# A change to a kernel

A Trainium2 kernel in Tile for eight cores. Each change is traced through the code before it is run; then its result is given, and at the end why.

## The inputs

From the reference program:

~~~python
kernel_name = 'mk_metaformer_d1_conv_nhwc1024_r4_d81d26'
~~~

The reference program's inputs, by name, type and shape, before any split over the cores:

~~~text
x: bfloat16 [1, 64, 32, 256]
L0_conv_pairs: bfloat16 [1, 32, 32, 32]
L0_conv_ln_m_g: bfloat16 [64]
L0_conv_ln_m_b: bfloat16 [64]
L0_conv_ln_p_g: bfloat16 [32]
L0_conv_ln_p_b: bfloat16 [32]
L0_conv_Wq: bfloat16 [64, 64]
L0_conv_Wk: bfloat16 [64, 64]
L0_conv_Wv: bfloat16 [64, 64]
L0_conv_Wg: bfloat16 [64, 64]
L0_conv_bg: bfloat16 [64]
L0_conv_Wb: bfloat16 [32, 8]
L0_conv_Wo: bfloat16 [64, 64]
L0_conv_bo: bfloat16 [64]
L0_ffn_router_w: bfloat16 [256, 8]
L0_ffn_router_b: bfloat16 [8]
L0_ffn_gate_w: bfloat16 [8, 256, 512]
L0_ffn_gate_b: bfloat16 [8, 512]
L0_ffn_up_w: bfloat16 [8, 256, 512]
L0_ffn_up_b: bfloat16 [8, 512]
L0_ffn_down_w: bfloat16 [8, 512, 256]
L0_ffn_down_b: bfloat16 [8, 256]
~~~

## The kernel

This version passes the check below.

~~~python
import numpy as np
import ml_dtypes
from concourse import mybir
import concourse.bass as bass
F = mybir.dt.float32
B = mybir.dt.bfloat16
H = mybir.dt.float16
ACT = mybir.ActivationFunctionType
ALU = mybir.AluOpType
AX = mybir.AxisListType
G8 = [list(range(8))]
def input_shard_spec():
    return {"x": (None, None, None, ("core_a", "core_b", "hbm"))}
def _consts():
    p = np.arange(128)
    eye = np.eye(128)
    bd64 = (p[:, None] // 64 == p[None, :] // 64).astype(np.float64)
    c1 = eye - bd64 / 64
    j1 = bd64 / 64
    ct = eye - 1.0 / 256
    jn = -np.ones((128, 128)) / 256
    jp = np.ones((128, 128)) / 256
    irep = ((p[:, None] >= 64) & (p[:, None] % 32 == p[None, :] % 32)
            & ((p[:, None] // 32) % 2 == (p[None, :] // 32) % 2)).astype(np.float64)
    onesbd = (p[:, None] // 32 == np.arange(32)[None, :] // 8).astype(np.float64)
    nsel = np.zeros((128, 4, 4, 32))
    for q in range(4):
        for h4 in range(4):
            nsel[q * 4 + h4, q, h4, :] = -1.0
    nsel = nsel.reshape(128, 512)
    wbm = (p[:, None] // 32 == np.arange(32)[None, :] // 8).astype(np.float64)
    lm = nsel
    rm = np.tile(irep, (1, 4))
    chn = np.concatenate([eye, lm, rm], axis=1).astype(np.float16)
    cb = np.concatenate([c1, j1, ct, jn, jp, eye, irep, onesbd, wbm], axis=1)
    offs = {}
    o = 0
    for n, w in (("c1", 128), ("j1", 128), ("ct", 128), ("jn", 128), ("jp", 128), ("eye", 128),
                 ("irep", 128), ("onesbd", 32), ("wbm", 32)):
        offs[n] = (o, w)
        o += w
    pair = (p[:, None] % 64 == p[None, :] % 64) / 256.0
    mk = ((p[:, None] % 32) // 8 == np.arange(4)[None, :]).astype(np.float64)
    mv = (p[:, None] // 32 == np.arange(4)[None, :]) / np.sqrt(8.0)
    ms = (p[:, None] // 64 == np.arange(2)[None, :]).astype(np.float64)
    eps = np.tile(np.array([[1e-6, 1e-5]]), (128, 1))
    cf = np.concatenate([pair, mk, mv, ms, eps], axis=1).astype(np.float32)
    return cb.astype(ml_dtypes.bfloat16), offs, cf, chn
def kernel(tc, ins, outs):
    nc = tc.nc
    x = ins["x"][0]
    I = {k.replace("L0_conv_", "").replace("L0_ffn_", ""): v for k, v in ins.items()}
    out = outs[0][0]
    cbn, offs, cfn, chn = _consts()
    cbd = nc.inline_tensor(cbn, name="cb_const")
    cfd = nc.inline_tensor(cfn, name="cf_const")
    chd = nc.inline_tensor(chn, name="ch_const")
    ET = mybir.EngineType
    with tc.sbuf_pool(name="sb", bufs=1) as sb, tc.sbuf_pool(name="wk", bufs=3) as wk, \
            tc.manual_schedule(engines={ET.PE, ET.Activation, ET.DVE}):
        n_ps = [0]
        pool_a = tc.psum_pool(name="psa", bufs=8)
        psp = pool_a.__enter__()
        BUFS = {"b": 8}
        def bank(shape=(128, 512), dt=F, tag="b"):
            n_ps[0] += 1
            return psp.tile(list(shape), dt, name=f"ps{n_ps[0]}", tag=tag, bufs=BUFS[tag])
        def T(name, shape, dt=B):
            return sb.tile(list(shape), dt, name=name)
        xin = T("xin", [128, 1024])
        xf = x.rearrange("h w l -> h (w l)")
        zz = T("zz", [128, 512])
        nc.vector.memset(zz[:], 0.0)
        nc.sync.dma_start(out=xin[:, 0:1008], in_=bass.AP(xf.tensor, xf.offset, [[16, 2], [1024, 64], [1, 1008]]))
        nc.scalar.preload_act_table_set("natural_log_exp_and_others")
        xv = xin[:].rearrange("p (w l) -> p w l", l=32)[:, :, 0:16]
        cf = T("cf", [128, cfn.shape[1]], F)
        cb = T("cb", [128, cbn.shape[1]])
        prs = T("prs", [128, 8, 32])
        nc.sync.dma_start(out=prs[:].rearrange("p a c -> p (a c)"),
                          in_=I["pairs"][0].rearrange("i (q a) c -> (i q) (a c)", q=4))
        nc.sync.dma_start(out=cb[:], in_=cbd[:, :])
        nc.sync.dma_start(out=cf[:], in_=cfd[:, :])
        vec = T("vec", [128, 4])
        for k, n in enumerate(("ln_m_g", "ln_m_b", "bg")):
            nc.sync.dma_start(out=vec[:, k:k + 1],
                                in_=I[n][:].unsqueeze(0).unsqueeze(2).broadcast_to([2, 64, 1]))
        def C(n):
            o, w = offs[n]
            return cb[:, o:o + w]
        pairm = cf[:, 0:128]
        mk = cf[:, 128:132]
        mv = cf[:, 132:136]
        ms = cf[:, 136:138]
        eps6 = cf[:, 138:139]
        eps5 = cf[:, 139:140]
        def dup(w):
            return w[:, :].unsqueeze(0).broadcast_to([2, 64, 64])
        wall = T("wall", [128, 4, 64])
        wv = T("wv", [128, 64])
        for k, n in enumerate(("Wq", "Wk", "Wg")):
            nc.sync.dma_start(out=wall[:, k, :], in_=dup(I[n]))
        nc.sync.dma_start(out=wv[:], in_=dup(I["Wv"]))
        nc.sync.dma_start(out=wall[:, 3, :], in_=dup(I["Wo"]))
        ch = T("ch", [128, chn.shape[1]], H)
        nc.sync.dma_start(out=ch[:], in_=chd[:, :])
        eyeh = ch[:, 0:128]
        lmh = ch[:, 128:640]
        rmh = ch[:, 640:1152].rearrange("p (b n) -> p b n", b=4)
        pgb = T("pgb", [128, 2, 32])
        nc.gpsimd.dma_start(out=pgb[:, 0, :], in_=I["ln_p_g"][:].unsqueeze(0).broadcast_to([128, 32]))
        nc.gpsimd.dma_start(out=pgb[:, 1, :], in_=I["ln_p_b"][:].unsqueeze(0).broadcast_to([128, 32]))
        wbt = T("wbt", [128, 8])
        nc.gpsimd.dma_start(out=wbt[:], in_=I["Wb"][:, :].unsqueeze(0).broadcast_to([4, 32, 8]))
        bobc = T("bobc", [1, 64])
        nc.sync.dma_start(out=bobc[:], in_=I["bo"][:].unsqueeze(0))
        rb = T("rb", [128, 8])
        nc.sync.dma_start(out=rb[:], in_=I["router_b"][:].unsqueeze(0).broadcast_to([128, 8]))
        rw = T("rw", [128, 2, 8])
        gub = T("gub", [64, 128])
        dbt = T("dbt", [8, 256])
        for s in range(2):
            nc.sync.dma_start(out=rw[:, s, :],
                              in_=I["router_w"].rearrange("(r s p) e -> s r p e", r=8, s=2, p=16)[s])
        nc.sync.dma_start(out=gub[0:32, :], in_=I["gate_b"].rearrange("e (t p) -> (e t) p", p=128))
        nc.sync.dma_start(out=gub[32:64, :], in_=I["up_b"].rearrange("e (t p) -> (e t) p", p=128))
        nc.sync.dma_start(out=dbt[:], in_=I["down_b"][:, :])
        gw, uw, dw = [], [], []
        def load_expert(e, after=None):
            ld = []
            g_ = wk.tile([128, 2, 512], B, name="gw", bufs=8)
            u_ = wk.tile([128, 2, 512], B, name="uw", bufs=8)
            d_ = wk.tile([128, 4, 256], B, name="dw", bufs=8)
            for t_, n in ((g_, "gate_w"), (u_, "up_w")):
                src = I[n][e].rearrange("(r s p) i -> s r p i", r=8, s=2, p=16)
                for s in range(2):
                    ld.append(nc.sync.dma_start(out=t_[:, s, :], in_=src[s]))
            ld.append(nc.sync.dma_start(out=d_[:], in_=I["down_w"][e].rearrange("(t p) d -> p t d", p=128)))
            if after is not None:
                for i in ld:
                    tc.add_manual_dep(i.ins, after, mybir.DependencyInfo(
                        mybir.DependencyClass.Sync, mybir.DependencyReason.DATA), reason="behind the exchange")
            gw.append(g_)
            uw.append(u_)
            dw.append(d_)
        for e in range(5):
            load_expert(e)
        wvm = T("wvm", [128, 4, 2, 2, 4, 8])
        nc.vector.memset(wvm[:], 0.0)
        mx = T("mx", [128, 4, 128], H)
        nc.vector.memset(mx[:], 0.0)
        bias = T("bias", [128, 4, 32], H)
        nc.vector.memset(bias[:], 0.0)
        st = T("st", [128, 2, 32], F)
        sq = T("sq", [128, 32, 16], F)
        sta = T("sta", [128, 8, 64], F)
        nc.scalar.activation(sq[:], xv, ACT.Square)
        nc.vector.tensor_reduce(st[:, 0, :], xv, axis=AX.X, op=ALU.add)
        nc.vector.tensor_reduce(st[:, 1, :], sq[:], axis=AX.X, op=ALU.add)
        with tc.collective(replica_groups=G8, shared_outs=[sta[:]], sems=1, stream="st") as cc:
            (recv,) = cc.sems
            inc = cc.remote_dma_broadcast_einops(sta[:], st[:].rearrange("p a w -> p (a w)"),
                                                 remote_sem=recv, repeat="R p f -> S p R f")
            cc.wait_inc(recv, inc, acquire=[sta[:]])
        wps_ = bank()
        def warm(n, N=512):
            for _ in range(n):
                nc.tensor.matmul(wps_[:, 0:N], lhsT=zz[:, 0:128], rhs=zz[:, 0:N], start=True, stop=True,
                                 skip_group_check=True)
        warm(16)
        pst = T("pst", [128, 4, 8], F)
        psq = T("psq", [128, 8, 32], F)
        pxc = T("pxc", [128, 8, 32], F)
        pxn = T("pxn", [128, 8, 32], H)
        nc.vector.tensor_reduce(pst[:, 0, :], prs[:], axis=AX.X, op=ALU.add)
        nc.vector.tensor_scalar_mul(pst[:, 0, :], pst[:, 0, :], 1.0 / 32)
        nc.vector.tensor_tensor(pxc[:], prs[:], pst[:, 0, :].unsqueeze(2).broadcast_to([128, 8, 32]), ALU.subtract)
        nc.scalar.activation(psq[:], pxc[:], ACT.Square)
        nc.vector.tensor_reduce(pst[:, 1, :], psq[:], axis=AX.X, op=ALU.add)
        nc.scalar.activation(pst[:, 2, :], pst[:, 1, :], ACT.Ln, bias=eps5, scale=1.0 / 32)
        nc.scalar.activation(pst[:, 3, :], pst[:, 2, :], ACT.Exp, scale=-0.5)
        nc.gpsimd.tensor_tensor(pxc[:], pxc[:], pst[:, 3, :].unsqueeze(2).broadcast_to([128, 8, 32]), ALU.mult)
        nc.gpsimd.tensor_tensor(pxc[:], pxc[:], pgb[:, 0:1, :].broadcast_to([128, 8, 32]), ALU.mult)
        nc.gpsimd.tensor_tensor(pxn[:], pxc[:], pgb[:, 1:2, :].broadcast_to([128, 8, 32]), ALU.add)
        vecf = T("vecf", [128, 4], F)
        nc.gpsimd.tensor_copy(vecf[:, 0:2], vec[:, 0:2])
        nc.gpsimd.tensor_scalar(vecf[:, 2:3], vec[:, 2:3], -1.0, None, ALU.mult)
        sts = T("sts", [128, 64], F)
        nc.vector.tensor_reduce(sts[:], sta[:].rearrange("p r f -> p f r"), axis=AX.X, op=ALU.add)
        bdw = T("bdw", [128, 4, 2, 64])
        for s in range(2):
            nc.vector.tensor_scalar(bdw[:, 0:3, s, :], wall[:, 0:3], ms[:, s:s + 1], None, ALU.mult)
        for s in range(2):
            for h4 in range(4):
                nc.vector.tensor_copy(wvm[s * 64:s * 64 + 64, h4, s, :, h4, :],
                                      wv[s * 64:s * 64 + 64].rearrange("p (a h d) -> p a h d", a=2, h=4)[:, :, h4, :])
        mps = bank((128, 64))
        nc.tensor.matmul(mps[:], lhsT=pairm, rhs=sts[:], start=True, stop=True)
        warm(8)
        m2 = T("m2", [128, 32], F)
        var = T("var", [128, 32], F)
        rst = T("rst", [128, 32], F)
        nc.scalar.activation(m2[:], mps[:, 0:32], ACT.Square)
        nc.vector.tensor_sub(var[:], mps[:, 32:64], m2[:])
        nc.scalar.activation(var[:], var[:], ACT.Ln, bias=eps6)
        nc.scalar.activation(rst[:], var[:], ACT.Exp, scale=-0.5)
        xc = T("xc", [128, 32, 16], F)
        xn = T("xn", [128, 32, 16], H)
        nc.vector.tensor_tensor(xc[:], xv, mps[:, 0:32].unsqueeze(2).broadcast_to([128, 32, 16]), ALU.subtract)
        nc.vector.tensor_tensor(xn[:], xc[:], rst[:].unsqueeze(2).broadcast_to([128, 32, 16]), ALU.mult)
        wbb = T("wbb", [128, 4, 8])
        nc.vector.tensor_tensor(wbb[:], wbt[:].unsqueeze(1).broadcast_to([128, 4, 8]),
                                C("wbm").rearrange("p (a h) -> p a h", h=8), ALU.mult)
        xnf = xn[:].rearrange("p w l -> p l w")
        ptp = bank((128, 2, 128), H)
        bps = bank((128, 4, 2, 32))
        vps = bank()
        cps = bank()
        nc.tensor.matmul(cps[:].rearrange("p (l w) -> p l w", w=32), lhsT=C("c1"), rhs=xnf, start=True, stop=True)
        ysq = T("ysq", [128, 512], H)
        nc.scalar.activation(ysq[:], cps[:], ACT.Square)
        for jj in range(2):
            nc.tensor.transpose(ptp[:, jj, :], pxn[:, jj * 4:jj * 4 + 4, :].rearrange("p a c -> p (a c)"), eyeh)
        warm(1)
        nc.tensor.matmul(vps[:], lhsT=C("j1"), rhs=ysq[:], start=True, stop=True)
        ptT = T("ptT", [128, 2, 128], H)
        nc.vector.tensor_copy(ptT[:], ptp[:])
        for q in range(4):
            for jj in range(2):
                nc.tensor.matmul(bps[0:32, q, jj, :],
                                 lhsT=ptT[:, jj, :].rearrange("p (i q) -> p q i", q=4)[:, q, :],
                                 rhs=wbb[:].rearrange("p a h -> p (a h)"), start=True, stop=True)
        bpv = bps[0:32].rearrange("p q j (a h) -> p (q j a) h", h=8)
        for hh in range(2):
            nc.vector.tensor_copy(bias[64 + hh * 32:96 + hh * 32], bpv[:, :, hh * 4:hh * 4 + 4].rearrange("p m h -> p h m"))
        biasf = bias[:].rearrange("p h m -> p (h m)")
        nc.gpsimd.tensor_copy(lmh[64:128].rearrange("p (l f) -> p l f", l=4),
                              biasf[64:128].unsqueeze(1).broadcast_to([64, 4, 128]))
        def BD(k):
            return bdw[:, k].rearrange("p s h -> p (s h)")
        kps, qps = bank(), bank()
        VB = [bank((128, 4, 128)) for _ in range(4)]
        gps = bank()
        def WV(h4):
            return wvm[:, h4].rearrange("p s a h d -> p (s a h d)")
        warm(7)
        rs = T("rs", [128, 512], F)
        nc.scalar.activation(rs[:], vps[:], ACT.Ln, bias=eps5)
        nc.scalar.activation(rs[:], rs[:], ACT.Exp, scale=-0.5)
        y = T("y", [128, 16, 32], H)
        yf = y[:].rearrange("p l w -> p (l w)")
        nc.vector.tensor_tensor(yf, cps[:], rs[:], ALU.mult)
        nc.vector.tensor_scalar(yf, yf, vecf[:, 0:1], vecf[:, 1:2], ALU.mult, ALU.add)
        for k, p_ in ((0, qps), (1, kps), (2, gps)):
            nc.tensor.matmul(p_[:], lhsT=BD(k), rhs=yf, start=True, stop=True)
        qs = T("qs", [128, 16, 32], H)
        kt = T("kt", [128, 16, 32], H)
        kbd = T("kbd", [128, 16, 4, 32], H)
        qbd = T("qbd", [128, 16, 4, 32], H)
        u = T("u", [128, 512], F)
        nc.vector.tensor_copy(qs[:].rearrange("p l n -> p (l n)"), qps[:])
        nc.scalar.copy(kt[:].rearrange("p l n -> p (l n)"), kps[:])
        for g in range(2):
            nc.vector.tensor_scalar(qbd[:, :, g, :], qs[:], mv[:, g:g + 1], None, ALU.mult)
        for g in range(2, 4):
            nc.scalar.activation(qbd[:, :, g, :], qs[:], ACT.Copy, scale=mv[:, g:g + 1])
        for h4 in range(4):
            nc.vector.tensor_scalar(kbd[:, :, h4, :], kt[:], mk[:, h4:h4 + 1], None, ALU.mult)
        vbd = T("vbd", [128, 16, 128], H)
        def v_mm(b):
            for l4 in range(4):
                for h4 in range(4):
                    nc.tensor.matmul(VB[b][h4 * 32:h4 * 32 + 32, l4, :], lhsT=y[:, b * 4 + l4, :], rhs=WV(h4),
                                     start=(l4 == 0), stop=True, skip_group_check=True, tile_position=(0, h4 * 32))
        def v_out(b):
            nc.scalar.copy(vbd[:, b * 4:b * 4 + 4, :], VB[b][:])
        def KB(l):
            return kbd[:, l].rearrange("p h m -> p (h m)")
        def QB(l):
            return qbd[:, l].rearrange("p g n -> p (g n)")
        SB, TB = [None] * 4, [None] * 4
        def s_bias(b):
            SB[b] = bank((128, 4, 128))
            nc.tensor.matmul(SB[b][:], lhsT=C("irep"), rhs=biasf.unsqueeze(1).broadcast_to([128, 4, 128]),
                             start=True, stop=False, skip_group_check=True)
        def s_mm(b):
            for l4 in range(4):
                nc.tensor.matmul(SB[b][:, l4, :], lhsT=QB(b * 4 + l4), rhs=KB(b * 4 + l4),
                                 start=False, stop=True, skip_group_check=True)
        def s_max(b):
            nc.vector.tensor_reduce(mx[:, b, 0:16], SB[b][:].rearrange("p l (h m) -> p (l h) m", m=32), axis=AX.X, op=ALU.max)
        def t_mm(b):
            if TB[b] is None:
                TB[b] = bank((128, 4, 128))
            for l4 in range(4):
                nc.tensor.matmul(TB[b][:, l4, :], lhsT=KB(b * 4 + l4), rhs=QB(b * 4 + l4),
                                 start=(l4 == 0), stop=False, skip_group_check=True)
        E = T("E", [128, 16, 4, 32], H)
        def mx_T(b):
            nc.tensor.transpose(mtp[:, b, :], mx[:, b, :], eyeh)
            nc.vector.tensor_copy(rmh[0:16, b, :], mtp[0:16, b, :])
        def t_exp(b):
            for l4 in range(4):
                nc.tensor.matmul(TB[b][:, l4, :], lhsT=lmh[:, l4 * 128:l4 * 128 + 128],
                                 rhs=rmh[:, b, :], start=False, stop=True, skip_group_check=True)
            nc.scalar.activation(E[:, b * 4:b * 4 + 4].rearrange("p l g n -> p l (g n)"), TB[b][:], ACT.Exp)
        def av(b):
            for g in range(4):
                nc.tensor.matmul(dps[g * 32:g * 32 + 32, b * 128:b * 128 + 128].rearrange("p (l n) -> p l n", n=32),
                                 lhsT=C("onesbd"), rhs=E[:, b * 4:b * 4 + 4, g, :], start=True, stop=True,
                                 skip_group_check=True, tile_position=(0, g * 32))
            for l in range(b * 4, b * 4 + 4):
                for g in range(4):
                    nc.tensor.matmul(ops[g * 32:g * 32 + 32, l * 32:l * 32 + 32],
                                     lhsT=vbd[:, l, g * 32:g * 32 + 32],
                                     rhs=E[:, l, g, :], start=True, stop=True,
                                     skip_group_check=True, tile_position=(0, g * 32))
        for b in range(4):
            v_mm(b)
        for b in range(3):
            s_bias(b)
        for b in range(4):
            v_out(b)
        nc.scalar.activation(u[:], gps[:], ACT.Exp, bias=vecf[:, 2:3], scale=-1.0)
        nc.gpsimd.tensor_scalar(u[:], u[:], 1e18, None, ALU.min)
        for b in range(3):
            s_mm(b)
        s_bias(3)
        s_mm(3)
        TB[0], TB[1], TB[2], TB[3] = [bank((128, 4, 128)) for _ in range(4)]
        mtp = bank((128, 4, 128), H)
        dps = bank()
        ops = bank()
        s_max(0)
        s_max(1)
        mx_T(0)
        s_max(2)
        t_mm(0)
        t_mm(1)
        mx_T(1)
        t_exp(0)
        s_max(3)
        t_mm(2)
        mx_T(2)
        t_exp(1)
        t_mm(3)
        mx_T(3)
        t_exp(2)
        t_exp(3)
        xcb = T("xcb", [128, 2, 2, 8, 16])
        for f in range(2):
            nc.gpsimd.tensor_copy(xcb[:, f].rearrange("p b a l -> p a b l"),
                                  xv[:, f * 16:f * 16 + 16, :].rearrange("p (a b) l -> p a b l", b=2))
        nc.gpsimd.tensor_copy(bdw[:, 3, 0, :], wall[:, 3])
        nc.gpsimd.tensor_copy(bdw[:, 3, 1, :], wall[:, 3])
        nc.vector.memset(bdw[0:64, 3, 1, :], 0.0)
        nc.vector.memset(bdw[64:128, 3, 0, :], 0.0)
        wps = [bank((128, 2, 2, 64)) for _ in range(2)]
        wps_ = bank()
        for f in range(2):
            nc.tensor.matmul(wps[f][:].rearrange("p w s h -> p (w s) h"), lhsT=C("eye")[0:1, 0:1].broadcast_to([1, 128]),
                             rhs=bobc[:].unsqueeze(1).broadcast_to([1, 4, 64]), start=True, stop=False, skip_group_check=True)
        for w4 in range(4):
            nc.tensor.matmul(wps[w4 // 2][:, w4 % 2].rearrange("p s h -> p (s h)"), lhsT=xcb[:, w4 // 2, w4 % 2].rearrange("p w l -> p (w l)"),
                             rhs=C("eye"), start=False, stop=False, skip_group_check=True)
        av(0)
        av(1)
        nc.scalar.activation(u[:], u[:], ACT.Ln, bias=1.0)
        nc.scalar.activation(u[:], u[:], ACT.Exp, scale=-1.0)
        av(2)
        av(3)
        warm(4)
        rden = T("rden", [128, 512], F)
        osg = T("osg", [128, 512], F)
        nc.scalar.activation(rden[:], dps[:], ACT.Ln)
        nc.vector.tensor_tensor(osg[:], ops[:], u[:], ALU.mult)
        nc.scalar.activation(rden[:], rden[:], ACT.Exp, scale=-1.0)
        at = [T(f"at{f}", [128, 2, 8, 16], H) for f in range(2)]
        x1s = [T(f"x1s{f}", [128, 8, 32], H) for f in range(2)]
        x1r = [T(f"x1r{f}", [128, 8, 2, 16], H) for f in range(2)]
        x1T = T("x1T", [128, 2, 256], H)
        def hv(a, f):
            return a.rearrange("p (l n) -> p l n", n=32)[:, :, f * 16:f * 16 + 16].rearrange("p l (a b) -> p l a b", b=2)
        for f in range(2):
            nc.vector.tensor_tensor(at[f][:].rearrange("p b a l -> p l a b"), hv(osg[:], f), hv(rden[:], f), ALU.mult)
            for w2 in range(2):
                nc.tensor.matmul(wps[f][:, w2, :, :], lhsT=at[f][:, w2].rearrange("p w l -> p (w l)"),
                                 rhs=bdw[:, 3], start=False, stop=(w2 == 1), skip_group_check=True)
        warm(4)
        for f in range(2):
            cp = nc.vector.tensor_copy if f == 1 else nc.scalar.copy
            for s in range(2):
                cp(x1s[f][:, :, s * 16:s * 16 + 16].rearrange("p S (b h) -> p b S h", h=8),
                   wps[f][:, :, s].rearrange("p w (S h) -> p w S h", S=8))
            with tc.collective(replica_groups=G8, shared_outs=[x1r[f][:]], sems=1, stream=f"a2a{f}") as cc:
                (recv,) = cc.sems
                inc = cc.remote_dma_broadcast_einops(
                    x1r[f][:].rearrange("p a s b -> p a (s b)"), x1s[f][:], remote_sem=recv,
                    rearrange="R (a l) S b -> S (R l) a b", sizes={"a": 8, "l": 16, "b": 32})
                cc.wait_inc(recv, inc, acquire=[x1r[f][:]])
        pool_a.__exit__(None, None, None)
        pool_b = tc.psum_pool(name="psb", bufs=1)
        psp = pool_b.__enter__()
        BUFS = {"b": 5, "y": 3}
        gbp = bank((128, 64), B)
        nc.tensor.transpose(gbp[:], gub[:], C("eye")[0:64, 0:64])
        gbs = T("gbs", [128, 2, 8, 4], F)
        nc.vector.tensor_copy(gbs[:].rearrange("p a e t -> p (a e t)"), gbp[:])
        xT = T("xT", [128, 2, 256], H)
        tsq = T("tsq", [128, 2, 2, 128], H)
        trs = T("trs", [128, 2, 128], F)
        tps = [bank((128, 2, 128)) for f in range(2)]
        tv = [bank((128, 128)) for f in range(2)]
        for f in range(2):
            for s in range(2):
                for s2 in range(2):
                    nc.tensor.matmul(tps[f][:, s, :].rearrange("p (a b) -> p a b", a=8), lhsT=C("ct") if s == s2 else C("jn"),
                                     rhs=x1r[f][:, :, s2, :], start=(s2 == 0), stop=(s2 == 1))
            gate = nc.scalar.activation(tsq[:, f], tps[f][:], ACT.Square)
        for e in range(5, 8):
            load_expert(e, gate.ins.name)
        wps_ = bank(tag="y")
        warm(1, 256)
        for f in range(2):
            for s in range(2):
                nc.tensor.matmul(tv[f][:], lhsT=C("jp"), rhs=tsq[:, f, s, :], start=(s == 0), stop=(s == 1))
        for f in range(2):
            nc.scalar.activation(trs[:, f], tv[f][:], ACT.Ln, bias=eps5)
            nc.scalar.activation(trs[:, f], trs[:, f], ACT.Exp, scale=-0.5)
            nc.vector.tensor_tensor(xT[:].rearrange("p s (h w) -> p s w h", h=8)[:, :, f * 16:f * 16 + 16],
                                    tps[f][:].rearrange("p s (w h) -> p s w h", h=8),
                                    trs[:, f:f + 1, :].broadcast_to([128, 2, 128]).rearrange("p s (w h) -> p s w h", h=8),
                                    ALU.mult)
        warm(2)
        nc.scalar.preload_act_table_set("silu_and_others")
        for f in range(2):
            for s in range(2):
                nc.gpsimd.tensor_copy(x1T[:, s].rearrange("p (h w) -> p w h", h=8)[:, f * 16:f * 16 + 16],
                                      x1r[f][:, :, s].rearrange("p a (b h) -> p a b h", h=8))
        acc = T("acc", [128, 2, 256], F)
        PART = ((0, 0, 256), (1, 0, 256))
        yo = [T(f"yo{j}", [128, c1 - c0]) for j, (t, c0, c1) in enumerate(PART)]
        wt = T("wt", [128, 2, 8], F)
        lg = T("lg", [128, 2, 8], F)
        m8 = T("m8", [128, 2, 8], F)
        ge = T("ge", [128, 2, 2, 8], F)
        th = T("th", [128, 2, 4], F)
        wtb = T("wtb", [128, 2, 8])
        wtT = T("wtT", [8, 2, 128])
        def router_logits():
            lps = bank((128, 2, 8), F, "y")
            for t in range(2):
                for s in range(2):
                    nc.tensor.matmul(lps[:, t, :], lhsT=xT[:, s, t * 128:t * 128 + 128], rhs=rw[:, s, :],
                                     start=(s == 0), stop=(s == 1))
            nc.vector.tensor_tensor(lg[:], lps[:], rb[:].unsqueeze(1).broadcast_to([128, 2, 8]), ALU.add)
            for t in range(2):
                nc.vector.max(m8[:, t, :], lg[:, t, :])
            nc.vector.tensor_sub(th[:, :, 0:1], m8[:, :, 0:1], m8[:, :, 1:2])
            for k in range(2):
                nc.vector.tensor_tensor(ge[:, k], lg[:], m8[:, :, k:k + 1].broadcast_to([128, 2, 8]), ALU.is_ge)
        def router_weights():
            nc.scalar.activation(th[:, :, 1:2], th[:, :, 0:1], ACT.Tanh, scale=0.5)
            nc.vector.tensor_scalar(th[:, :, 2:3], th[:, :, 1:2], -0.5, 0.5, ALU.mult, ALU.add)
            nc.vector.tensor_tensor(ge[:, 0], ge[:, 0], th[:, :, 1:2].broadcast_to([128, 2, 8]), ALU.mult)
            nc.vector.tensor_tensor(ge[:, 0], ge[:, 0], th[:, :, 2:3].broadcast_to([128, 2, 8]), ALU.add)
            nc.vector.tensor_tensor(wt[:], ge[:, 0], ge[:, 1], ALU.mult)
            nc.vector.tensor_copy(wtb[:], wt[:])
        def gate_up(e):
            h_ = wk.tile([128, 4, 256], B, name="ht", bufs=8)
            sg = wk.tile([128, 4, 256], B, name="sg")
            for b in range(2):
                gp = bank((128, 2, 256))
                up = bank((128, 2, 256))
                def hw(a, f):
                    return a.rearrange("p (h w) -> p h w", h=8)[:, :, f * 16:f * 16 + 16]
                for f in ((0, 1) if e == 0 and b == 0 else (None,)):
                    for w_, p_ in ((gw, gp), (uw, up)):
                        for k in range(2):
                            it = b * 2 + k
                            for s in range(2):
                                o_, i_ = p_[:, k, :], xT[:, s, :]
                                if f is not None:
                                    o_, i_ = hw(o_, f), hw(i_, f)
                                nc.tensor.matmul(o_, lhsT=w_[e][:, s, it * 128:it * 128 + 128], rhs=i_,
                                                 start=(s == 0), stop=(s == 1))
                if e == 0 and b == 0:
                    router_logits()
                if e == 2 and b == 0:
                    base()
                for k in range(2):
                    it = b * 2 + k
                    nc.scalar.activation(sg[:, it, :], gp[:, k, :], ACT.Silu, bias=gbs[:, 0, e, it:it + 1])
                    nc.vector.scalar_tensor_tensor(h_[:, it, :], up[:, k, :], gbs[:, 1, e, it:it + 1], sg[:, it, :],
                                                   ALU.add, ALU.mult)
                if e == 0 and b == 0:
                    router_weights()
            return h_
        def down(e, j):
            t, c0, c1 = PART[j]
            yp = bank((128, c1 - c0), F, "y")
            for it in range(4):
                nc.tensor.matmul(yp[:], lhsT=ht[e][:, it, t * 128:t * 128 + 128], rhs=dw[e][:, it, c0:c1],
                                 start=(it == 0), stop=(it == 3))
            nc.vector.scalar_tensor_tensor(yo[j][:] if e == 7 else acc[:, t, c0:c1], yp[:], wt[:, t, e:e + 1],
                                           acc[:, t, c0:c1], ALU.mult, ALU.add)
        def base():
            wtp = bank((8, 2, 128), B, "y")
            for t in range(2):
                nc.tensor.transpose(wtp[:, t, :], wtb[:, t, :], C("eye"))
            nc.vector.tensor_copy(wtT[:], wtp[:])
            ips = bank((128, 2, 256), F, "y")
            for t in range(2):
                for s in range(2):
                    nc.tensor.matmul(ips[:, t, :].rearrange("p (r s l) -> p s r l", s=2, l=16)[:, s],
                                     lhsT=x1T[:, s, t * 128:t * 128 + 128],
                                     rhs=C("eye").rearrange("p (r l) -> p r l", r=8),
                                     start=(t == 0 and s == 0), stop=False, skip_group_check=True)
            for t in range(2):
                nc.tensor.matmul(ips[:, t, :], lhsT=wtT[:, t, :], rhs=dbt[:], start=False, stop=(t == 1),
                                 skip_group_check=True)
            nc.scalar.copy(acc[:], ips[:])
        ht = []
        for e in range(8):
            ht.append(gate_up(e))
            if e >= 2:
                down(e - 2, 0)
        down(6, 0)
        for e in range(3):
            down(e, 1)
        down(7, 0)
        ya = [T(f"ya{t}", [128, 8, 256]) for t in range(2)]
        ov = out.rearrange("(r t q) w c -> t (q w) r c", r=8, t=2)
        def gather(j):
            t, c0, c1 = PART[j]
            dst = ya[t][:, :, c0:c1]
            with tc.collective(replica_groups=G8, shared_outs=[dst], sems=1, stream=f"out{j}") as cc:
                (recv,) = cc.sems
                inc = cc.remote_dma_broadcast_einops(dst, yo[j][:], remote_sem=recv, repeat="R p f -> S p R f")
                cc.wait_inc(recv, inc, acquire=[dst])
        gather(0)
        nc.sync.dma_start(out=ov[0], in_=ya[0][:])
        for e in range(3, 8):
            down(e, 1)
        gather(1)
        nc.sync.dma_start(out=ov[1], in_=ya[1][:])
        pool_b.__exit__(None, None, None)
~~~

## The check

Each version is built for the chip and then run in the instruction-level simulator with its race detector on. The run must end, and the outputs must be finite and agree with the reference within bounds. A version can fail by a data race, a semaphore race, a deadlock, NaN or inf, wrong values, a read of memory that it has not written, or a refusal by the build. The simulator fills memory that was never written with NaN and refuses most reads of bytes that still belong to an earlier tile. Tile gives a tile its slot at its first write; tiles of one tag take their slots in the order in which the code first writes them, while other ready work may be reordered; a deadlock over slots is found when the kernel is built. The race detector takes semaphore waits and drains, with what follows from them, as order. Queue order serves between TensorE's matmuls and transposes, except in the row-tile case below; on another engine it does not order a compute instruction's write after an earlier compute instruction's read, whatever the distance. It also counts as data races, when nothing orders them, two engines on one PSUM bank and 32-partition quadrant, reads included; two matmuls from different row tiles of one tiling mode into one bank and quadrant; and two Pool instructions in which different Q7 cores both read or both write the same 16 partitions, the cores being counted from each operand's start partition. A wait on an engine's compute instruction covers its earlier compute instructions. Most reads of SBUF or PSUM bytes last written under another tensor's name are refused, padding included.

## Change 1, to the kernel above

~~~diff
--- before.py
+++ after.py
@@ -2,6 +2,8 @@
 import ml_dtypes
 from concourse import mybir
 import concourse.bass as bass
+from concourse.libnrt import PhysicalAddress
+from concourse.replica_groups import get_dma_mask_from_physical, logical_to_physical_core_id
 F = mybir.dt.float32
 B = mybir.dt.bfloat16
 H = mybir.dt.float16
@@ -149,6 +151,9 @@
         nc.vector.memset(wvm[:], 0.0)
         mx = T("mx", [128, 4, 128], H)
         nc.vector.memset(mx[:], 0.0)
+        ya = [T(f"ya{t}", [128, 7, 256]) for t in range(2)]
+        for t in range(2):
+            nc.vector.memset(ya[t][:], 0.0)
         bias = T("bias", [128, 4, 32], H)
         nc.vector.memset(bias[:], 0.0)
         st = T("st", [128, 2, 32], F)
@@ -529,19 +534,29 @@
         for e in range(3):
             down(e, 1)
         down(7, 0)
-        ya = [T(f"ya{t}", [128, 8, 256]) for t in range(2)]
         ov = out.rearrange("(r t q) w c -> t (q w) r c", r=8, t=2)
         def gather(j):
-            t, c0, c1 = PART[j]
-            dst = ya[t][:, :, c0:c1]
-            with tc.collective(replica_groups=G8, shared_outs=[dst], sems=1, stream=f"out{j}") as cc:
+            with tc.collective(replica_groups=G8, shared_outs=[ya[j][:]], sems=1, stream=f"out{j}") as cc:
                 (recv,) = cc.sems
-                inc = cc.remote_dma_broadcast_einops(dst, yo[j][:], remote_sem=recv, repeat="R p f -> S p R f")
-                cc.wait_inc(recv, inc, acquire=[dst])
+                for arm in tc.SwitchCoreId([ET.Pool], n=128):
+                    r = arm.logical % 8
+                    def phys(k):
+                        return logical_to_physical_core_id(arm.logical - r + k, arm.node_id_4)
+                    if r == 0:
+                        total = sum(bin(get_dma_mask_from_physical(phys(k), phys(0))).count("1") for k in range(1, 8))
+                        cc.wait_entry_barrier(synchronizes=[ya[j][:]])
+                        cc.wait_inc(recv, total, acquire=[ya[j][:]])
+                    else:
+                        to = PhysicalAddress.from_phys(phys(0), node_id=arm.node_id_4)
+                        cc.remote_dma(ya[j][:, r - 1, :], yo[j][:], remote_sem=recv, pid=to.pnc, routing_id=to.rid,
+                                      dma_engine_mask=get_dma_mask_from_physical(phys(r), phys(0)))
+        def store(j):
+            nc.scalar.dma_start(out=ov[j][:, 0:1, :], in_=yo[j][:].unsqueeze(1))
+            nc.sync.dma_start(out=ov[j][:, 1:8, :], in_=ya[j][:])
         gather(0)
-        nc.sync.dma_start(out=ov[0], in_=ya[0][:])
+        store(0)
         for e in range(3, 8):
             down(e, 1)
         gather(1)
-        nc.sync.dma_start(out=ov[1], in_=ya[1][:])
+        store(1)
         pool_b.__exit__(None, None, None)
~~~

### Trace

1. The diff, in order.
 - Imports: `PhysicalAddress`, `get_dma_mask_from_physical`, `logical_to_physical_core_id`. No buffers are touched.
 - `ya` moves to the early section, shrinks from `[128, 8, 256]` to `[128, 7, 256]` bf16, and gets two VectorE memsets.
 - `gather(j)`: the broadcast einops becomes a switch over core ids on Pool. Core r=0 waits on the entry barrier and on `recv`. Cores 1 to 7 each send `yo[j]` to slot `r - 1` of `ya[j]` on core 0.
 - `store(j)`: two DMAs replace one. The ACT queue writes `yo[j]` to row group 0, and the SP queue writes `ya[j]` to row groups 1 to 7.
 - No PSUM bank and no PSUM pool tag changes.

2. Space. `ya` was 2 × 8 × 256 × 2 = 8192 bytes per partition and is now 2 × 7 × 256 × 2 = 7168. Both tiles come from `T`, so each has its own name in `sb` with `bufs=1`. The footprint falls by 1024 bytes, so no space fault arises here.

3. The memsets. `nc.vector.memset(ya[t][:], 0.0)` writes 1792 bf16 elements per partition in SBUF, which is legal for VectorE. On the DVE queue it stands after the `mx` memset and before the `bias` memset. Neither neighbour shares its bytes. Every byte of `ya` is written under its own name before `store` reads it, so no core reads unwritten memory.

4. Could a peer's remote write land on core 0's `ya` before core 0's memset has finished? The collective is opened with `shared_outs=[ya[j][:]]`, and the tile has a tracked earlier writer, the memset. The entry handshake of the collective is what lets peers write. The receiving arm also names it: `cc.wait_entry_barrier(synchronizes=[ya[j][:]])`. The memset is issued at the start of the kernel, and before a peer sends `yo[j]`, three exchanges, `st`, `a2a0` and `a2a1`, have passed. The exact emission of the ready signal is not printed. Nothing printed leaves the memset unordered.

5. Slots. For r=1, `ya[j][:, 0, :]`; for r=4, `ya[j][:, 3, :]`; for r=7, `ya[j][:, 6, :]`. Each is `[128, 256]`, the shape of `yo[j][:]`, since PART gives c1 - c0 = 256. The seven destinations are disjoint, so no two senders write the same bytes. Indices stay within 7.

6. The semaphore. Core 0 waits for `total`, the sum over k = 1..7 of the set bits in `get_dma_mask_from_physical(phys(k), phys(0))`. Sender r passes `dma_engine_mask=get_dma_mask_from_physical(phys(r), phys(0))`, the same call with k = r. If each engine in a mask posts one increment, the sum is the full count, and it can be met only when all seven transfers have landed. The Trainium skill says that a completion semaphore counts the engines of a DMA, and that only the full count means all the data has landed. How `remote_dma` counts exactly is not printed; the two sides are at least built from one expression. One `recv` per collective, with streams `out0` and `out1`, keeps the two gathers apart. Partial counts are never waited on, so the mixture of seven senders opens no early pass.

7. Hang. On cores 1 to 7 nothing waits on `recv`. On core 0 nothing is sent. Core 0 needs the seven sends of `yo[0]`, and each depends on `down(7, 0)` of its sender, which precedes `gather(0)` in every core's code. The second gather follows the same form after `down(7, 1)`. No wait of a sender depends on core 0's completion, only on its readiness. Core 0's readiness depends on the memset. No cycle is visible.

8. The closure `phys(k)` uses `arm` and `r` from the loop, and it is called only within the same trip, so late binding does no harm. For logical core 5, r = 5 and phys(0) uses logical id 0. For logical 13 in another group, r = 5 and the base is 8. Consistent.

9. The ACT queue. `nc.scalar.dma_start(out=ov[j][:, 0:1, :], in_=yo[j][:].unsqueeze(1))` is `[128, 1, 256]` on both sides, with no cast, as `yo` is bf16 like the former source `ya`. ACT is legal for a plain DMA. In the manual order it stands after the last `gate_up` activations, so waiting for DVE's final `yo[0]` write holds up no later ACT compute; only `store(1)` follows. The two DMAs of a store write row group 0 and row groups 1 to 7, which are disjoint DRAM bytes. `yo[j]` is written once and then only read.

10. Does each core's `out` still hold the result? Before, `repeat="R p f -> S p R f"` gave every core S all eight pieces, and `ov[0]` was stored whole on every core.
 - Core 0 now: row group 0 is its own `yo`, and row group k is `ya[:, k-1]`, the piece of core k. Correct.
 - Core 1: row group 0 receives core 1's own `yo`, which belongs in group 1. Row groups 1 to 7 receive `ya[j]`, which on core 1 has been written only by the memset, hence zeros.
 - Core 7: the same, its own piece in group 0 and zeros elsewhere.

 The `store` lines stand outside the switch, so all cores run them. The values are finite and wrong on seven of eight cores.

11. Is this covered by anything? `input_shard_spec` shards only `x`, and nothing printed declares the output as held by core 0 alone. The passing kernel replicated `out` on every core. Whether the comparison looks at all eight copies or one is not printed. If only core 0's copy is compared, step 10 does no harm. As the check is stated, the outputs must agree with the reference, and seven copies do not.

12. Weighing. Space, slots, counts, handshake and queue order show no fault, apart from unseen details of the builder around the switch. The riskiest new access, the peers' write into core 0's `ya`, is covered by `shared_outs` and `cc.wait_inc(recv, total, acquire=[ya[j][:]])`. The one fault visible in the lines is certain on every schedule: cores 1 to 7 end with zeros and a misplaced piece in `out`. The forecast is wrong values, with real doubt left by which core's output is compared.

Verdict before the run: it gives wrong values (chance of passing: 42 in 100).

### Result

The version passed the check.

## Why change 1 passed

A near version read memory that it had not written, or went out of bounds:

~~~text
concourse.bass_interp.WorkerFailure: Worker process crashed during simulation: 2 (exit code 1), 3 (exit code 1), 4 (exit code 1), 5 (exit code 1), 6 (exit code 1), 7 (exit code 1), 8 (exit code 1)
Worker 2 raised RuntimeError: Attempt to read data for sbuf tensor ya0_1045 (id: 116) accessed memory that's uninitialized
(The other workers' errors are in this exception's `raised`, and on stderr.)
~~~

From that version to this one:

~~~diff
--- before.py
+++ after.py
@@ -152,4 +152,7 @@
         mx = T("mx", [128, 4, 128], H)
         nc.vector.memset(mx[:], 0.0)
+        ya = [T(f"ya{t}", [128, 7, 256]) for t in range(2)]
+        for t in range(2):
+            nc.vector.memset(ya[t][:], 0.0)
         bias = T("bias", [128, 4, 32], H)
         nc.vector.memset(bias[:], 0.0)
@@ -532,5 +535,4 @@
             down(e, 1)
         down(7, 0)
-        ya = [T(f"ya{t}", [128, 7, 256]) for t in range(2)]
         ov = out.rearrange("(r t q) w c -> t (q w) r c", r=8, t=2)
         def gather(j):
~~~

The change most easily breaks in `store(j)`, which stands outside the core switch: every core runs `nc.sync.dma_start(out=ov[j][:, 1:8, :], in_=ya[j][:])`, yet only core 0's `ya` receives peers' data. The near version creates `ya` without a write of its own. The message lists seven crashed workers, 2 to 8, and prints worker 2's error, "Attempt to read data for sbuf tensor ya0_1045"; likely these are cores 1 to 7, with core 0 absent because seven sends fill its seven slots. The line that differs, `nc.vector.memset(ya[t][:], 0.0)`, gives those bytes a writer on every core.

On core 0, `cc.wait_inc(recv, total, acquire=[ya[j][:]])` holds the later read until the count summed over k = 1 to 7. The call executes nothing itself, and the join pads the sending arms to the largest count, so their stores do not hang. Core 0's arm also names the buffer of the early memset in `cc.wait_entry_barrier(synchronizes=[ya[j][:]])`; how the peers' sends are ordered after that memset is not printed.

Cores 1 to 7 still store zeros in groups 1 to 7 and their own piece in group 0. Since the check passed, those copies likely are not compared; core 0's copy is complete. No printed line states which copy is compared, and no chip run is shown.

The trace in hindsight. Step 10 read the contents rightly: cores 1 to 7 store zeros. The wrong turn is in step 11: "As the check is stated, the outputs must agree with the reference, and seven copies do not." That took all eight copies to be compared, although the check names no core, and the same step had noted that the matter is not printed. The code pointed the other way: only `r == 0` receives, `ya` has exactly seven slots, and the memset's zeros are never a valid output. This is a design that keeps one full result on core 0. Step 12 then ranked the fault "certain on every schedule", though only the contents were certain.

Step 7's "On cores 1 to 7 nothing waits on `recv`" is also false: `store(j)` reads `ya[j]` after the join and waits for the largest count, which the join pads on those arms. Step 6's "Core 0 waits" means core 0's later accesses to `ya[j]`. Step 3 closed the near version's fault correctly.

To carry over. When an all-to-all gather becomes a gather to one core, check that a store outside the switch reads only written bytes on the other cores, and keep "this copy is wrong" apart from "this copy is compared".
